# DLRM tower: finer-grained handoffs between PE and ACT in the three MLP layers, reordered layer 1 products, and a new order for the first pair's steps and the weight split

A Trainium2 kernel in raw Bass, reviewed for correctness before it was run.

## The reference

~~~python
import numpy as np
import jax
import jax.numpy as jnp
def _softmax(x, axis=-1):
    return jax.nn.softmax(x, axis=axis)
def _gelu(x):
    return jax.nn.gelu(x, approximate=True)
def _silu(x):
    return jax.nn.silu(x)
def _sigmoid(x):
    return jax.nn.sigmoid(x)
def _layernorm(x, axis=-1, eps=1e-05):
    m = jnp.mean(x, axis=axis, keepdims=True)
    v = jnp.var(x, axis=axis, keepdims=True)
    return (x - m) / jnp.sqrt(v + eps)
def _scatter_add(tgt, idx, src, axis=0):
    return tgt.at[idx].add(src)
def _segment_sum(src, seg, n):
    return jax.ops.segment_sum(src, seg, n)
kernel_name = 'mk_dlrm_tower_d1_rec_r8_ec299b'
def setup_inputs(seed: int=0):
    np.random.seed(seed)
    _w = jnp.asarray
    def _rec_inputs():
        import jax
        import jax.numpy as jnp
        _tk = jax.random.key(seed)
        ids = jnp.stack([jax.random.randint(jax.random.fold_in(_tk, 200 + f), (2048,), 0, v, jnp.int32) for f, v in enumerate([1250, 1250, 1250, 12500, 12500, 12500, 1000, 12500, 125000, 1000, 1000, 1250, 1000, 1250, 1000, 1000, 1000, 12500, 1000, 1250, 1250, 12500, 12500, 12500, 1000, 1000])], axis=1)
        tbl_0 = 0.05 * jax.random.normal(jax.random.fold_in(_tk, 500 + 0), (1250, 128), jnp.float32)
        tbl_1 = 0.05 * jax.random.normal(jax.random.fold_in(_tk, 500 + 1), (1250, 128), jnp.float32)
        tbl_2 = 0.05 * jax.random.normal(jax.random.fold_in(_tk, 500 + 2), (1250, 128), jnp.float32)
        tbl_3 = 0.05 * jax.random.normal(jax.random.fold_in(_tk, 500 + 3), (12500, 128), jnp.float32)
        tbl_4 = 0.05 * jax.random.normal(jax.random.fold_in(_tk, 500 + 4), (12500, 128), jnp.float32)
        tbl_5 = 0.05 * jax.random.normal(jax.random.fold_in(_tk, 500 + 5), (12500, 128), jnp.float32)
        tbl_6 = 0.05 * jax.random.normal(jax.random.fold_in(_tk, 500 + 6), (1000, 128), jnp.float32)
        tbl_7 = 0.05 * jax.random.normal(jax.random.fold_in(_tk, 500 + 7), (12500, 128), jnp.float32)
        tbl_8 = 0.05 * jax.random.normal(jax.random.fold_in(_tk, 500 + 8), (125000, 128), jnp.float32)
        tbl_9 = 0.05 * jax.random.normal(jax.random.fold_in(_tk, 500 + 9), (1000, 128), jnp.float32)
        tbl_10 = 0.05 * jax.random.normal(jax.random.fold_in(_tk, 500 + 10), (1000, 128), jnp.float32)
        tbl_11 = 0.05 * jax.random.normal(jax.random.fold_in(_tk, 500 + 11), (1250, 128), jnp.float32)
        tbl_12 = 0.05 * jax.random.normal(jax.random.fold_in(_tk, 500 + 12), (1000, 128), jnp.float32)
        tbl_13 = 0.05 * jax.random.normal(jax.random.fold_in(_tk, 500 + 13), (1250, 128), jnp.float32)
        tbl_14 = 0.05 * jax.random.normal(jax.random.fold_in(_tk, 500 + 14), (1000, 128), jnp.float32)
        tbl_15 = 0.05 * jax.random.normal(jax.random.fold_in(_tk, 500 + 15), (1000, 128), jnp.float32)
        tbl_16 = 0.05 * jax.random.normal(jax.random.fold_in(_tk, 500 + 16), (1000, 128), jnp.float32)
        tbl_17 = 0.05 * jax.random.normal(jax.random.fold_in(_tk, 500 + 17), (12500, 128), jnp.float32)
        tbl_18 = 0.05 * jax.random.normal(jax.random.fold_in(_tk, 500 + 18), (1000, 128), jnp.float32)
        tbl_19 = 0.05 * jax.random.normal(jax.random.fold_in(_tk, 500 + 19), (1250, 128), jnp.float32)
        tbl_20 = 0.05 * jax.random.normal(jax.random.fold_in(_tk, 500 + 20), (1250, 128), jnp.float32)
        tbl_21 = 0.05 * jax.random.normal(jax.random.fold_in(_tk, 500 + 21), (12500, 128), jnp.float32)
        tbl_22 = 0.05 * jax.random.normal(jax.random.fold_in(_tk, 500 + 22), (12500, 128), jnp.float32)
        tbl_23 = 0.05 * jax.random.normal(jax.random.fold_in(_tk, 500 + 23), (12500, 128), jnp.float32)
        tbl_24 = 0.05 * jax.random.normal(jax.random.fold_in(_tk, 500 + 24), (1000, 128), jnp.float32)
        tbl_25 = 0.05 * jax.random.normal(jax.random.fold_in(_tk, 500 + 25), (1000, 128), jnp.float32)
        _rk = jax.random.fold_in(_tk, 7)
        r_dense_features = -0.000520686 + 1.00062 * jax.random.normal(jax.random.fold_in(_rk, 101), (2048, 128), jnp.float32)
        W_top1 = 0.0405887 * jax.random.normal(jax.random.fold_in(_tk, 801), (607, 512), jnp.float32)
        W_top2 = 0.0441942 * jax.random.normal(jax.random.fold_in(_tk, 802), (512, 256), jnp.float32)
        W_top3 = 0.0625 * jax.random.normal(jax.random.fold_in(_tk, 803), (256, 1), jnp.float32)
        b_top1 = jnp.zeros((512,), jnp.float32)
        b_top2 = jnp.zeros((256,), jnp.float32)
        return (r_dense_features, ids, tbl_0, tbl_1, tbl_2, tbl_3, tbl_4, tbl_5, tbl_6, tbl_7, tbl_8, tbl_9, tbl_10, tbl_11, tbl_12, tbl_13, tbl_14, tbl_15, tbl_16, tbl_17, tbl_18, tbl_19, tbl_20, tbl_21, tbl_22, tbl_23, tbl_24, tbl_25, W_top1, b_top1, W_top2, b_top2, W_top3)
    r_dense_features, ids, tbl_0, tbl_1, tbl_2, tbl_3, tbl_4, tbl_5, tbl_6, tbl_7, tbl_8, tbl_9, tbl_10, tbl_11, tbl_12, tbl_13, tbl_14, tbl_15, tbl_16, tbl_17, tbl_18, tbl_19, tbl_20, tbl_21, tbl_22, tbl_23, tbl_24, tbl_25, W_top1, b_top1, W_top2, b_top2, W_top3 = _rec_inputs()
    def _L0_rec_setup():
        import jax, jax.numpy as jnp
        import numpy as np
        B, F, D = (2048, 26, 128)
        key = jax.random.key(seed)
        k1, k2 = jax.random.split(key)
        dense_features = jax.random.normal(k1, (B, D), dtype=jnp.float32)
        sparse_values = jax.random.normal(k2, (B, F, D), dtype=jnp.float32)
        return {'dense_features': dense_features, 'sparse_values': sparse_values}
    _L0_rec_all = _L0_rec_setup()
    _L0_rec_in = {k: v for k, v in _L0_rec_all.items() if k in ()}
    del _L0_rec_all
    return {'r_dense_features': r_dense_features, 'ids': ids, 'tbl_0': tbl_0, 'tbl_1': tbl_1, 'tbl_2': tbl_2, 'tbl_3': tbl_3, 'tbl_4': tbl_4, 'tbl_5': tbl_5, 'tbl_6': tbl_6, 'tbl_7': tbl_7, 'tbl_8': tbl_8, 'tbl_9': tbl_9, 'tbl_10': tbl_10, 'tbl_11': tbl_11, 'tbl_12': tbl_12, 'tbl_13': tbl_13, 'tbl_14': tbl_14, 'tbl_15': tbl_15, 'tbl_16': tbl_16, 'tbl_17': tbl_17, 'tbl_18': tbl_18, 'tbl_19': tbl_19, 'tbl_20': tbl_20, 'tbl_21': tbl_21, 'tbl_22': tbl_22, 'tbl_23': tbl_23, 'tbl_24': tbl_24, 'tbl_25': tbl_25, 'W_top1': W_top1, 'b_top1': b_top1, 'W_top2': W_top2, 'b_top2': b_top2, 'W_top3': W_top3}
def reference(r_dense_features, ids, tbl_0, tbl_1, tbl_2, tbl_3, tbl_4, tbl_5, tbl_6, tbl_7, tbl_8, tbl_9, tbl_10, tbl_11, tbl_12, tbl_13, tbl_14, tbl_15, tbl_16, tbl_17, tbl_18, tbl_19, tbl_20, tbl_21, tbl_22, tbl_23, tbl_24, tbl_25, W_top1, b_top1, W_top2, b_top2, W_top3):
    import jax
    import jax.numpy as jnp
    def _L0_rec_ref(dense_features, sparse_values):
        import jax, jax.numpy as jnp
        import numpy as np
        B, F, D = (2048, 26, 128)
        sd = jnp.einsum('bfd,bd->bf', sparse_values, dense_features)
        ss = jnp.einsum('bfd,bgd->bfg', sparse_values, sparse_values)
        iu, ju = jnp.triu_indices(F, k=1)
        pairs = ss[:, iu, ju]
        return jnp.concatenate([dense_features, sd, pairs], axis=1)
    e = jnp.stack([tbl_0[ids[:, 0]], tbl_1[ids[:, 1]], tbl_2[ids[:, 2]], tbl_3[ids[:, 3]], tbl_4[ids[:, 4]], tbl_5[ids[:, 5]], tbl_6[ids[:, 6]], tbl_7[ids[:, 7]], tbl_8[ids[:, 8]], tbl_9[ids[:, 9]], tbl_10[ids[:, 10]], tbl_11[ids[:, 11]], tbl_12[ids[:, 12]], tbl_13[ids[:, 13]], tbl_14[ids[:, 14]], tbl_15[ids[:, 15]], tbl_16[ids[:, 16]], tbl_17[ids[:, 17]], tbl_18[ids[:, 18]], tbl_19[ids[:, 19]], tbl_20[ids[:, 20]], tbl_21[ids[:, 21]], tbl_22[ids[:, 22]], tbl_23[ids[:, 23]], tbl_24[ids[:, 24]], tbl_25[ids[:, 25]]], axis=1)
    z = _L0_rec_ref(r_dense_features, e)
    z = z.reshape(z.shape[0], -1)
    h = jnp.concatenate([z, r_dense_features], axis=1)
    h = jnp.maximum(h @ W_top1 + b_top1, 0.0)
    h = jnp.maximum(h @ W_top2 + b_top2, 0.0)
    y = h @ W_top3
    return y
_drawn_inputs = setup_inputs
def setup_inputs(seed=0):
    import zlib
    import numpy as np
    out = dict(_drawn_inputs(seed))
    spreads = {'b_top1': (0.0, 0.1), 'b_top2': (0.0, 0.1)}
    factors = {}
    for name, (base, spread) in spreads.items():
        noise = np.random.default_rng([zlib.crc32(name.encode()), seed]).standard_normal(out[name].shape)
        drawn = base * np.exp(spread * noise) if base else spread * noise
        out[name] = jnp.asarray(drawn.astype(out[name].dtype))
    for name, factor in factors.items():
        out[name] = (out[name] * factor).astype(out[name].dtype)
    return out
~~~

## The kernel before

This version passed the check below.

~~~python
from contextlib import ExitStack
import numpy as np
import concourse.bass as bass
from concourse import mybir
P = 128
QUAD = 32
TILES = 2
CHUNK = 4
GROUP = 4
GROUPS_PER_UNIT = 16
ROWS_AT_MOST = 1024
SLOTS = 4
ON_CHIP = (14, 15, 16, 24, 25)
DMA = 16
CHUNK_VECTORS = [[0, 1, 2, 3], [4, 5, 6, 7], [8, 9, 10, 11], [17, 18, 19, 20], [21, 22, 23], [12, 13, 26]]
DOT_BLOCKS = {0: (0, 1), 1: (2, 3)}
STEPS = [("look up", 2), ("place", 2), ("layer 1", 0), ("build", 4), ("look up", 3), ("place", 3), ("layer 1", 1),
         ("look up", 4), ("place", 4), ("layer 1", 2), ("transpose 0", 0), ("transpose 0", 1), ("layer 1", 3),
         ("transpose 0", 2), ("build next", 0), ("layer 1", 4), ("transpose 0", 3), ("layer 1", 5),
         ("transpose 0", 4), ("transpose 0", 5), ("build next", 1), ("layer 1", 6), ("gram", 0),
         ("transpose 1", 0), ("transpose 1", 1), ("layer 1", 7), ("transpose 1", 2), ("transpose 1", 3),
         ("gram", 1), ("transpose 1", 4), ("transpose 1", 5), ("split", 0), ("layer 2", 0), ("layer 2", 1),
         ("gram", 2), ("look up next", 0), ("gram", 3), ("place next", 0), ("build next", 2), ("split", 1),
         ("layer 2", 2), ("look up next", 1), ("place next", 1), ("build next", 3), ("layer 2", 3), ("layer 3", 0)]
FIRST_STEPS = [("look up", 2), ("place", 2), ("build", 4), ("look up", 3), ("place", 3), ("look up", 4), ("place", 4),
               ("transpose 0", 0), ("transpose 0", 1), ("transpose 0", 2), ("transpose 0", 3), ("transpose 0", 4),
               ("transpose 0", 5), ("gram", 0), ("build next", 0), ("gram", 1), ("build next", 1), ("transpose 1", 0),
               ("transpose 1", 1), ("transpose 1", 2), ("transpose 1", 3), ("transpose 1", 4), ("transpose 1", 5),
               ("split", 0), ("gram", 2), ("look up next", 0), ("gram", 3), ("place next", 0), ("build next", 2),
               ("split", 1), ("look up next", 1), ("place next", 1), ("build next", 3)]
LAST_STEPS = [("look up", 2), ("place", 2), ("layer 1", 0), ("build", 4), ("look up", 3), ("place", 3), ("layer 1", 1),
              ("look up", 4), ("place", 4), ("layer 1", 2), ("transpose 0", 0), ("transpose 0", 1), ("layer 1", 3),
              ("transpose 0", 2), ("layer 1", 4), ("transpose 0", 3), ("layer 1", 5), ("transpose 0", 4),
              ("transpose 0", 5), ("layer 1", 6), ("gram", 0), ("transpose 1", 0), ("transpose 1", 1), ("layer 1", 7),
              ("transpose 1", 2), ("transpose 1", 3), ("gram", 1), ("transpose 1", 4), ("transpose 1", 5), ("split", 0),
              ("layer 2", 0), ("layer 2", 1), ("gram", 2), ("layer 2", 2), ("layer 2", 3), ("gram", 3), ("split", 1),
              ("layer 3", 0)]
SPLIT_WEIGHTS_AFTER = ("transpose 0", 5)
WEIGHT_PARTS = 4
def runs_of(vectors):
    runs = []
    for n, v in enumerate(vectors):
        if runs and v == runs[-1][0] + runs[-1][1]:
            runs[-1][1] += 1
        else:
            runs.append([v, 1, n])
    return runs
def dlrm_tower(nc, table, dense, ids, ids_t, W1, b1, W2, b2, W3, out):
    fp32, fp32r, int32 = mybir.dt.float32, mybir.dt.float32r, mybir.dt.int32
    ALU, ACT = mybir.AluOpType, mybir.ActivationFunctionType
    B, F = ids.shape
    D = dense.shape[1]
    N1, N2 = W2.shape
    V = F + 1
    KT = -(-F // 4)
    last_rows = (F - 4 * (KT - 1)) * QUAD
    NS = P * TILES
    PAIRS = B // NS
    UNITS = P // (GROUP * GROUPS_PER_UNIT)
    C1, C2 = N1 // P, N2 // P
    first_pair_row = D + F
    last_dense_row = first_pair_row + F * (F - 1) // 2
    WEIGHT_DMAS = 6 + (F - 1) + 4
    gathered = [f for f in range(F) if f not in ON_CHIP]
    sources = gathered + [F]
    G, X = len(gathered), len(ON_CHIP)
    TR = table[ON_CHIP[0]].shape[0]
    M = ROWS_AT_MOST // P
    TP = TR // M
    assert all(table[f].shape[0] == TR for f in ON_CHIP) and TP * M == TR
    CHUNKS = len(CHUNK_VECTORS)
    assert sorted(sum(CHUNK_VECTORS, [])) == sources
    ahead = [("look up", n) for kind, n in STEPS if kind == "look up next"]
    fills = ahead + [step for step in STEPS if step[0] in ("look up", "transpose 0", "transpose 1")]
    FILLS = len(fills)
    assert FILLS == X + 2 * CHUNKS
    def fill_no(p, kind, n):
        at = p * FILLS + fills.index(("look up" if kind == "place" else kind, n))
        return at % 2, at // 2
    def last_fill(p, h, b):
        kinds = (f"transpose {h}", "look up")
        return max(fill_no(p, *fill)[1] for fill in fills if fill[0] in kinds and fill_no(p, *fill)[0] == b)
    with ExitStack() as ctx:
        def sb(name, shape, dt=fp32):
            return ctx.enter_context(nc.sbuf_tensor(name, shape, dt))
        def sem(name):
            return ctx.enter_context(nc.semaphore(name))
        ids_sb = sb("ids_sb", [P, SLOTS, F], int32)
        rows = sb("rows", [P, SLOTS, G, D])
        dense_rows = sb("dense_rows", [P, TILES, D])
        ids_wide = sb("ids_wide", [TP, X, NS], int32)
        row_id = sb("row_id", [TP, M], int32)
        onehot = sb("onehot", [TP, 2, M, NS], fp32r)
        table_hi = sb("table_hi", [TP, X, M, D], fp32r)
        table_lo = sb("table_lo", [TP, X, M, D], fp32r)
        vecs = sb("vecs", [D, NS, QUAD])
        dots = sb("dots", [P, KT + 1, NS])
        dots_hi = sb("dots_hi", [P, KT + 1, NS], fp32r)
        dots_lo = sb("dots_lo", [P, KT + 1, NS], fp32r)
        h1 = sb("h1", [P, C1, NS])
        h2 = sb("h2", [P, C2, NS])
        y = sb("y", [QUAD + 1, PAIRS // 2, NS])
        w1_hi = sb("w1_hi", [P, KT + 1, N1], fp32r)
        w1_lo = sb("w1_lo", [P, KT + 1, N1], fp32r)
        w2 = sb("w2", [P, C1, N2])
        w3 = sb("w3", [P, C2])
        bias1 = sb("bias1", [P, C1])
        bias2 = sb("bias2", [P, C2])
        ident = sb("ident", [P, P])
        staging = [place[0:TP].rearrange(flat)[:, s * M * D:(s + 1) * M * D]
                   for place, flat, tables in ((dots, "p k s -> p (k s)", 2), (vecs, "p s v -> p (s v)", X - 2))
                   for s in range(tables)]
        w1 = rows[:, 2:4].rearrange("p s g d -> p (s g d)")[:, 0:(KT + 2) * N1].rearrange("p (k n) -> p k n", n=N1)
        weight_parts = [slice(k, k + (KT + 1) // WEIGHT_PARTS) for k in range(0, KT + 1, (KT + 1) // WEIGHT_PARTS)]
        fill_ps = [ctx.enter_context(nc.psum_tensor(f"fill_ps{b}", [P, CHUNK, P], fp32)) for b in range(2)]
        gram_ps = ctx.enter_context(nc.psum_tensor("gram_ps", [P, GROUPS_PER_UNIT, P], fp32))
        mlp_ps = [ctx.enter_context(nc.psum_tensor(f"mlp_ps{b}", [P, 2, NS], fp32)) for b in range(2)]
        looked_up = [fill_ps[b][:].rearrange("d v s -> d (v s)")[:, 0:NS] for b in range(2)]
        ids_landed = [sem(f"ids_landed{s}") for s in range(SLOTS)]
        dense_landed = [sem(f"dense_landed{h}") for h in range(TILES)]
        rows_landed = [sem(f"rows_landed{s}") for s in range(SLOTS)]
        gathers_begun = sem("gathers_begun")
        ids_wide_landed = sem("ids_wide_landed")
        table_landed = [sem(f"table_landed{x}") for x in range(X)]
        table_hi_ready = sem("table_hi_ready")
        table_lo_ready = sem("table_lo_ready")
        weights_landed = sem("weights_landed")
        w1_zeroed = sem("w1_zeroed")
        w1_summed = sem("w1_summed")
        w1_hi_ready = sem("w1_hi_ready")
        w1_lo_ready = sem("w1_lo_ready")
        ident_zeroed = sem("ident_zeroed")
        ident_ready = sem("ident_ready")
        row_id_ready = sem("row_id_ready")
        pads_zeroed = sem("pads_zeroed")
        onehot_ready = sem("onehot_ready")
        filled = [sem(f"filled{b}") for b in range(2)]
        moved = [sem(f"moved{b}") for b in range(2)]
        gram_ready = sem("gram_ready")
        dots_moved = [sem(f"dots_moved{e}") for e in range(2)]
        split_hi = sem("split_hi")
        split_lo = sem("split_lo")
        dots_padded = sem("dots_padded")
        layer1_ready = sem("layer1_ready")
        h1_ready = sem("h1_ready")
        layer2_ready = sem("layer2_ready")
        h2_ready = sem("h2_ready")
        y_ps_ready = sem("y_ps_ready")
        y_moved = sem("y_moved")
        out_written = sem("out_written")
        ids_of = ids.rearrange("(q s p) f -> q s p f", s=SLOTS, p=P)
        dense_of = dense.rearrange("(i h p) d -> i h p d", h=TILES, p=P)
        def run_pairs(engine, pair):
            pair(0, 0, first=True)
            with engine.Fori(0, PAIRS // 2 - 1) as q:
                pair(q, 1)
                pair(q + 1, 0)
            pair(PAIRS // 2 - 1, 1, last=True)
        def before(q, p):
            return (q, 0) if p else (q - 1, 1)
        def after(q, p):
            return (q + 1, 0) if p else (q, 1)
        def steps(q, p, first, last):
            for kind, n in FIRST_STEPS if first else LAST_STEPS if last else STEPS:
                if kind.startswith("layer"):
                    if not first:
                        yield kind, n, *before(q, p)
                elif kind.endswith("next"):
                    if not last:
                        yield kind[:-5], n, *after(q, p)
                else:
                    yield kind, n, q, p
        def move_fill(copy, b, kind, n):
            if kind == "place":
                return copy(vecs[:, :, ON_CHIP[n]], looked_up[b])
            h = int(kind[-1])
            for f, m, at in runs_of(CHUNK_VECTORS[n]):
                last = copy(vecs[:, h * P:(h + 1) * P, f:f + m].rearrange("d s v -> d v s"), fill_ps[b][:, at:at + m, :])
                if f + m == V:
                    last = copy(dots[:, KT, h * P:(h + 1) * P], fill_ps[b][:, at + m - 1, :])
            return last
        def move_dots(copy, blocks, h, u):
            at = h * P + u * GROUP * GROUPS_PER_UNIT
            for s in blocks:
                for r in range(4):
                    n = len(range(r, F, 4))
                    last = copy(
                        dots[r * QUAD:(r + 1) * QUAD, 0:n, at + s:at + GROUP * GROUPS_PER_UNIT:GROUP]
                        .rearrange("f k g -> f g k"),
                        gram_ps[s * QUAD:(s + 1) * QUAD, :, s * F + r:(s + 1) * F:4])
            return last
        block = ctx.enter_context(nc.Block())
        @block.sync
        def _(sp):
            for s in range(SLOTS):
                sp.dma_start(ids_sb[:, s, :], ids_of[0, s]).then_inc(ids_landed[s], DMA)
                if s < TILES:
                    sp.dma_start(dense_rows[:, s, :], dense_of[0, s]).then_inc(dense_landed[s], DMA)
                if s < 2:
                    sp.dma_start(staging[s], table[ON_CHIP[s]].rearrange("(p m) d -> p (m d)", m=M)).then_inc(table_landed[s], DMA)
            sp.dma_start(ids_wide[:], ids_t[:, 0:NS].partition_broadcast(TP)).then_inc(ids_wide_landed, DMA)
            for x in range(2, X):
                sp.dma_start(staging[x], table[ON_CHIP[x]].rearrange("(p m) d -> p (m d)", m=M)).then_inc(table_landed[x], DMA)
            sp.dma_start(w1[:, KT, :], W1[0:D, :]).then_inc(weights_landed, DMA)
            sp.dma_start(w1[:, KT + 1, :], W1[last_dense_row:last_dense_row + D, :]).then_inc(weights_landed, DMA)
            sp.dma_start(w2[:], W2.rearrange("(c p) n -> p c n", p=P)).then_inc(weights_landed, DMA)
            sp.dma_start(w3[:], W3.rearrange("(c p) o -> p (c o)", p=P), allow_slow_non_contiguous=True).then_inc(weights_landed, DMA)
            sp.dma_start(bias1[:], b1.rearrange("(c p) -> p c", p=P), allow_slow_non_contiguous=True).then_inc(weights_landed, DMA)
            sp.dma_start(bias2[:], b2.rearrange("(c p) -> p c", p=P), allow_slow_non_contiguous=True).then_inc(weights_landed, DMA)
            sp.wait_ge(w1_zeroed, 1)
            row = first_pair_row
            for g in range(F - 1):
                at, n = (g % 4) * QUAD, F - 1 - g
                sp.dma_start(w1[at + g + 1:at + F, g // 4, :], W1[row:row + n, :]).then_inc(weights_landed, DMA)
                row += n
            for r in range(4):
                at, n = r * QUAD + F, len(range(r, F, 4))
                sp.dma_start(w1[at:at + 1, 0:n, :],
                              W1[D + r:D + F:4, :].rearrange("(o k) n -> o k n", o=1)).then_inc(weights_landed, DMA)
            def load_pair(i, p, q_of_slots):
                if q_of_slots is not None:
                    for s in (2 * p, 2 * p + 1):
                        sp.wait_ge(rows_landed[s], q_of_slots * (G * DMA))
                        sp.dma_start(ids_sb[:, s, :], ids_of[bass.ds(q_of_slots, 1), s].rearrange("o p f -> (o p) f")).then_inc(ids_landed[s], DMA)
                sp.wait_ge(onehot_ready, i * X)
                cols = ids_t[:, i * NS:(i + 1) * NS] if isinstance(i, int) else ids_t[:, bass.ds(i * NS, NS)]
                sp.dma_start(ids_wide[:], cols.partition_broadcast(TP)).then_inc(ids_wide_landed, DMA)
                for h in range(TILES):
                    (q, pp) = (0, 0) if isinstance(i, int) else before(q_of_slots, p)
                    b, no = fill_no(pp, f"transpose {h}", CHUNKS - 1)
                    sp.wait_ge(filled[b], q * FILLS + (no + 1))
                    tile = dense_of[i, h] if isinstance(i, int) else dense_of[bass.ds(i, 1), h].rearrange("o p d -> (o p) d")
                    sp.dma_start(dense_rows[:, h, :], tile).then_inc(dense_landed[h], DMA)
            load_pair(1, 1, None)
            with sp.Fori(1, PAIRS // 2) as q:
                for p in range(2):
                    load_pair(2 * q + p, p, q)
            sp.wait_ge(y_moved, PAIRS)
            out_of = out.rearrange("(q p s) o -> p (o q) s", p=2, s=NS)
            for p in range(2):
                sp.dma_start(out_of[p:p + 1], y[p * QUAD:p * QUAD + 1]).then_inc(out_written, DMA)
            sp.wait_ge(out_written, 2 * DMA)
        @block.gpsimd
        def _(pool):
            nc.gpsimd.memset(ident[:], 0.0).then_inc(ident_zeroed, 1)
            pool.wait_ge(ident_zeroed, 1)
            nc.gpsimd.affine_select(out=ident[:], in_=ident[:], compare_op=ALU.not_equal, fill=1.0,
                                    base=0, pattern=[[-1, P]], channel_multiplier=1).then_inc(ident_ready, 1)
            nc.gpsimd.iota(row_id[:], pattern=[[1, M]], base=0, channel_multiplier=M).then_inc(row_id_ready, 1)
            def gather(s):
                for n, f in enumerate(gathered):
                    nc.gpsimd.indirect_dma_start(
                        out=rows[:, s, n, :], out_offset=None, in_=table[f],
                        in_offset=bass.IndirectOffsetOnAxis(ap=ids_sb[:, s, f:f + 1], axis=0),
                    ).then_inc(rows_landed[s], DMA)
            for s in range(SLOTS):
                if s == 2:
                    pool.wait_ge(w1_lo_ready, WEIGHT_PARTS)
                pool.wait_ge(ids_landed[s], DMA)
                gather(s)
            with pool.Fori(1, PAIRS // 2) as q:
                for s in range(SLOTS):
                    pool.wait_ge(ids_landed[s], (q + 1) * DMA)
                    b, no = fill_no(s // 2, f"transpose {s % 2}", CHUNKS - 1)
                    pool.wait_ge(filled[b], (q - 1) * FILLS + (no + 1))
                    pool.sem_inc(gathers_begun, 1)
                    gather(s)
        @block.scalar
        def _(act):
            def copy(out_ap, in_ap):
                return nc.scalar.activation(out_ap, in_ap, ACT.Copy)
            def relu1(q, p, b):
                act.wait_ge(layer1_ready, (2 * q + p) * 2 + (b + 1))
                for c in (2 * b, 2 * b + 1):
                    last = nc.scalar.activation(h1[:, c, :], mlp_ps[b][:, c % 2, :], ACT.Relu, bias=bias1[:, c:c + 1])
                last.then_inc(h1_ready, 1)
            def relu2(q, p):
                act.wait_ge(layer2_ready, 2 * q + (p + 1))
                for m in range(C2):
                    last = nc.scalar.activation(h2[:, m, :], mlp_ps[m][:, 0, :], ACT.Relu, bias=bias2[:, m:m + 1])
                last.then_inc(h2_ready, 1)
            def split(q, p, h):
                for e in range(2):
                    act.wait_ge(dots_moved[e], (2 * q + p) * (TILES * UNITS) + ((h + 1) * UNITS))
                tile = slice(h * P, (h + 1) * P)
                copy(dots_hi[:, :, tile], dots[:, :, tile]).then_inc(split_hi, 1)
            def place(q, p, kind, n):
                b, no = fill_no(p, kind, n)
                if b == 1:
                    act.wait_ge(filled[1], q * FILLS + (no + 1))
                    move_fill(copy, 1, kind, n).then_inc(moved[1], 1)
            def pair(i, h, first=False, last=False):
                for kind, n, q, p in steps(i, h, first, last):
                    if kind.startswith("transpose") or kind == "place":
                        place(q, p, kind, n)
                    elif kind == "gram":
                        act.wait_ge(gram_ready, (2 * q + p) * (TILES * UNITS) + (n + 1))
                        move_dots(copy, DOT_BLOCKS[1], n // UNITS, n % UNITS).then_inc(dots_moved[1], 1)
                    elif kind == "split":
                        split(q, p, n)
                    elif kind == "layer 1" and n % 4 == 3:
                        relu1(q, p, n // 4)
                    elif (kind, n) == ("layer 2", 2 * C2 - 1):
                        relu2(q, p)
                    if first and (kind, n) == SPLIT_WEIGHTS_AFTER:
                        act.wait_ge(w1_summed, 1)
                        for part in weight_parts:
                            copy(w1_hi[:, part], w1[:, part]).then_inc(w1_hi_ready, 1)
            for x in range(X):
                act.wait_ge(table_landed[x], DMA)
                copy(table_hi[:, x].rearrange("p m d -> p (m d)"), staging[x]).then_inc(table_hi_ready, 1)
            act.wait_ge(table_lo_ready, X)
            for _, n in ahead:
                place(0, 0, "place", n)
            run_pairs(act, pair)
            for b in range(2):
                relu1(PAIRS // 2 - 1, 1, b)
            relu2(PAIRS // 2 - 1, 1)
        @block.vector
        def _(dve):
            def build_onehot(q, p, x):
                if x >= 2:
                    b, no = fill_no(p, "look up", x - 2)
                    dve.wait_ge(filled[b], q * FILLS + (no + 1))
                nc.vector.tensor_tensor(
                    onehot[:, x % 2], ids_wide[:, x, :].unsqueeze(1).to_broadcast([TP, M, NS]),
                    row_id[:].unsqueeze(2).to_broadcast([TP, M, NS]), ALU.is_equal).then_inc(onehot_ready, 1)
            def move_y(q, p):
                dve.wait_ge(y_ps_ready, 2 * q + (p + 1))
                to = y[p * QUAD:p * QUAD + 1, q, :] if isinstance(q, int) else \
                    y[p * QUAD:p * QUAD + 1, bass.ds(q, 1), :].rearrange("o q s -> o (q s)")
                nc.vector.tensor_scalar(to, mlp_ps[1][0:1, 1, :], 1.0, None, ALU.mult).then_inc(y_moved, 1)
            def split(q, p, h):
                dve.wait_ge(split_hi, (2 * q + p) * TILES + (h + 1))
                tile = slice(h * P, (h + 1) * P)
                nc.vector.tensor_tensor(dots_lo[:, :, tile], dots[:, :, tile], dots_hi[:, :, tile].bitcast(fp32),
                                        ALU.subtract).then_inc(split_lo, 1)
            def place(q, p, kind, n):
                b, no = fill_no(p, kind, n)
                if b == 0:
                    dve.wait_ge(filled[0], q * FILLS + (no + 1))
                    move_fill(nc.vector.tensor_copy, 0, kind, n).then_inc(moved[0], 1)
            def pair(i, h, first=False, last=False):
                for kind, n, q, p in steps(i, h, first, last):
                    if kind.startswith("transpose") or kind == "place":
                        place(q, p, kind, n)
                    elif kind == "gram":
                        dve.wait_ge(gram_ready, (2 * q + p) * (TILES * UNITS) + (n + 1))
                        move_dots(nc.vector.tensor_copy, DOT_BLOCKS[0], n // UNITS, n % UNITS).then_inc(dots_moved[0], 1)
                    elif kind == "split":
                        split(q, p, n)
                    elif kind == "layer 3":
                        move_y(q, p)
                    elif kind == "build":
                        if n == 0:
                            dve.wait_ge(ids_wide_landed, (2 * q + (p + 1)) * DMA)
                        build_onehot(q, p, n)
                    if first and (kind, n) == SPLIT_WEIGHTS_AFTER:
                        dve.wait_ge(weights_landed, WEIGHT_DMAS * DMA)
                        nc.vector.tensor_tensor(w1[:, KT, :], w1[:, KT, :], w1[:, KT + 1, :], ALU.add).then_inc(w1_summed, 1)
                        for at, part in enumerate(weight_parts):
                            dve.wait_ge(w1_hi_ready, at + 1)
                            nc.vector.tensor_tensor(w1_lo[:, part], w1[:, part], w1_hi[:, part].bitcast(fp32),
                                                    ALU.subtract).then_inc(w1_lo_ready, 1)
            nc.vector.memset(w1[:, 0:KT, :], 0.0).then_inc(w1_zeroed, 1)
            for x in range(X):
                dve.wait_ge(table_hi_ready, x + 1)
                nc.vector.tensor_tensor(table_lo[:, x].rearrange("p m d -> p (m d)"), staging[x],
                                        table_hi[:, x].rearrange("p m d -> p (m d)").bitcast(fp32),
                                        ALU.subtract).then_inc(table_lo_ready, 1)
                if x in (1, 2):
                    if x == 1:
                        dve.wait_ge(row_id_ready, 1)
                        dve.wait_ge(ids_wide_landed, DMA)
                    build_onehot(0, 0, x - 1)
            dve.wait_ge(table_lo_ready, X)
            nc.vector.memset(dots[last_rows:P, KT - 1, :], 0.0).then_inc(dots_padded, 1)
            nc.vector.memset(vecs[:, :, V:QUAD], 0.0).then_inc(pads_zeroed, 1)
            for _, n in ahead:
                place(0, 0, "place", n)
            for x in range(2, 4):
                build_onehot(0, 0, x)
            run_pairs(dve, pair)
            move_y(PAIRS // 2 - 1, 1)
        @block.tensor
        def _(pe):
            def wait_bank(q, p, b, no):
                if not (isinstance(q, int) and q == 0 and no == 0):
                    pe.wait_ge(moved[b], q * FILLS + no)
            def look_up(q, p, x, first):
                b, no = fill_no(p, "look up", x)
                if first:
                    pe.wait_ge(table_lo_ready, x + 1)
                pe.wait_ge(onehot_ready, (2 * q + p) * X + (x + 1))
                wait_bank(q, p, b, no)
                for m in range(M):
                    for part in (table_hi, table_lo):
                        last = nc.tensor.matmul(looked_up[b], part[:, x, m, :], onehot[:, x % 2, m, :],
                                                start=(m == 0 and part is table_hi), stop=(m == M - 1 and part is table_lo))
                last.then_inc(filled[b], 1)
            def transpose(q, p, h, n):
                b, no = fill_no(p, f"transpose {h}", n)
                s = 2 * p + h
                if n == 0:
                    pe.wait_ge(rows_landed[s], (q + 1) * (G * DMA))
                    pe.wait_ge(dense_landed[h], (2 * q + (p + 1)) * DMA)
                wait_bank(q, p, b, no)
                for at, v in enumerate(CHUNK_VECTORS[n]):
                    source = dense_rows[:, h, :] if v == F else rows[:, s, gathered.index(v), :]
                    last = nc.tensor.transpose(fill_ps[b][:, at, :], source, ident[:])
                last.then_inc(filled[b], 1)
            def gram(q, p, n, first):
                h, u = n // UNITS, n % UNITS
                if first and n == 0:
                    pe.wait_ge(pads_zeroed, 1)
                    pe.wait_ge(dots_padded, 1)
                if u == 0:
                    for b in range(2):
                        pe.wait_ge(moved[b], q * FILLS + (last_fill(p, h, b) + 1))
                if not (first and n == 0):
                    for e in range(2):
                        pe.wait_ge(dots_moved[e], (2 * q + p) * (TILES * UNITS) + n)
                for g in range(GROUPS_PER_UNIT):
                    at = h * P + (u * GROUPS_PER_UNIT + g) * GROUP
                    last = nc.tensor.matmul(gram_ps[:, g, 0:GROUP * F].rearrange("p (s g) -> p s g", s=GROUP),
                                            vecs[:, at:at + GROUP, :].rearrange("d s v -> d (s v)"),
                                            vecs[:, at:at + GROUP, 0:F], start=True, stop=True)
                last.then_inc(gram_ready, 1)
            def layer1(q, p, n):
                if n == 0:
                    pe.wait_ge(split_lo, (2 * q + (p + 1)) * TILES)
                c, half = n // 2, (KT + 1) // 2
                to, cols = mlp_ps[c // 2][:, c % 2, :], slice(c * P, (c + 1) * P)
                for k in range(n % 2 * half, KT + 1 if n % 2 else half):
                    for turn, (a, b) in enumerate(((w1_hi, dots_hi), (w1_hi, dots_lo), (w1_lo, dots_hi))):
                        last = nc.tensor.matmul(to, a[:, k, cols], b[:, k, :], start=(k == turn == 0), stop=(k == KT and turn == 2))
                if n % 4 == 3:
                    last.then_inc(layer1_ready, 1)
            def layer2(q, p, n):
                if n == 0:
                    pe.wait_ge(h1_ready, (2 * q + p) * 2 + 2)
                m = n // 2
                for c in range(n % 2 * C1 // 2, (n % 2 + 1) * C1 // 2):
                    last = nc.tensor.matmul(mlp_ps[m][:, 0, :], w2[:, c, m * P:(m + 1) * P], h1[:, c, :],
                                            start=(c == 0), stop=(c == C1 - 1))
                if n == 2 * C2 - 1:
                    last.then_inc(layer2_ready, 1)
            def layer3(q, p):
                pe.wait_ge(h2_ready, 2 * q + (p + 1))
                for m in range(C2):
                    last = nc.tensor.matmul(mlp_ps[1][0:1, 1, :], w3[:, m:m + 1], h2[:, m, :],
                                            start=(m == 0), stop=(m == C2 - 1))
                last.then_inc(y_ps_ready, 1)
            def pair(i, h, first=False, last=False):
                for kind, n, q, p in steps(i, h, first, last):
                    if kind == "look up":
                        look_up(q, p, n, first)
                    elif kind in ("transpose 0", "transpose 1"):
                        transpose(q, p, int(kind[-1]), n)
                    elif kind == "gram":
                        gram(q, p, n, first)
                    elif kind == "layer 1":
                        layer1(q, p, n)
                    elif kind == "layer 2":
                        layer2(q, p, n)
                    elif kind == "layer 3":
                        layer3(q, p)
            pe.wait_ge(ident_ready, 1)
            for _, n in ahead:
                look_up(0, 0, n, True)
            run_pairs(pe, pair)
            pe.wait_ge(y_moved, PAIRS - 1)
            for n in range(2 * C1):
                layer1(PAIRS // 2 - 1, 1, n)
            for n in range(2 * C2):
                layer2(PAIRS // 2 - 1, 1, n)
            layer3(PAIRS // 2 - 1, 1)
def kernel(**inputs):
    import concourse.bacc as bacc
    from concourse.bass_utils import run_bass_kernel_spmd
    nc = bacc.Bacc("TRN2", target_bir_lowering=False, num_devices=1)
    inputs["ids_t"] = np.asarray(inputs["ids"]).T[list(ON_CHIP)]
    arrays, aps = {}, {}
    for name, a in inputs.items():
        a = np.ascontiguousarray(a)
        arrays[f"in_{name}"] = a
        aps[name] = nc.dram_tensor(f"in_{name}", a.shape, mybir.dt.from_np(a.dtype), kind="ExternalInput").ap()
    B, F = inputs["ids"].shape
    out = nc.dram_tensor("out_y", (B, 1), mybir.dt.float32, kind="ExternalOutput").ap()
    dlrm_tower(nc, [aps[f"tbl_{f}"] for f in range(F)], aps["r_dense_features"], aps["ids"], aps["ids_t"],
               aps["W_top1"], aps["b_top1"], aps["W_top2"], aps["b_top2"], aps["W_top3"], out)
    return run_bass_kernel_spmd(nc, [arrays], core_ids=[0]).results[0]["out_y"]
~~~

## The change

The change shortens the waits between the tensor and scalar engines in the MLP. Layer 1 starts once `dots_hi` is ready and leaves the `dots_lo` products for its second half. Layer 2 starts on the first half of `h1`, and the second ReLU and layer 3 proceed one 128-column block at a time. The first pair's steps are reordered so that the first gram comes before the `W_top1` split, which then overlaps with the remaining work.

~~~diff
--- before.py
+++ after.py
@@ -23,20 +23,20 @@
          ("gram", 2), ("look up next", 0), ("gram", 3), ("place next", 0), ("build next", 2), ("split", 1),
          ("layer 2", 2), ("look up next", 1), ("place next", 1), ("build next", 3), ("layer 2", 3), ("layer 3", 0)]
 FIRST_STEPS = [("look up", 2), ("place", 2), ("build", 4), ("look up", 3), ("place", 3), ("look up", 4), ("place", 4),
                ("transpose 0", 0), ("transpose 0", 1), ("transpose 0", 2), ("transpose 0", 3), ("transpose 0", 4),
-               ("transpose 0", 5), ("gram", 0), ("build next", 0), ("gram", 1), ("build next", 1), ("transpose 1", 0),
-               ("transpose 1", 1), ("transpose 1", 2), ("transpose 1", 3), ("transpose 1", 4), ("transpose 1", 5),
-               ("split", 0), ("gram", 2), ("look up next", 0), ("gram", 3), ("place next", 0), ("build next", 2),
+               ("transpose 0", 5), ("build next", 0), ("gram", 0), ("gram", 1), ("transpose 1", 0), ("transpose 1", 1),
+               ("transpose 1", 2), ("transpose 1", 3), ("transpose 1", 4), ("transpose 1", 5), ("split", 0),
+               ("build next", 1), ("gram", 2), ("look up next", 0), ("gram", 3), ("place next", 0), ("build next", 2),
                ("split", 1), ("look up next", 1), ("place next", 1), ("build next", 3)]
 LAST_STEPS = [("look up", 2), ("place", 2), ("layer 1", 0), ("build", 4), ("look up", 3), ("place", 3), ("layer 1", 1),
               ("look up", 4), ("place", 4), ("layer 1", 2), ("transpose 0", 0), ("transpose 0", 1), ("layer 1", 3),
               ("transpose 0", 2), ("layer 1", 4), ("transpose 0", 3), ("layer 1", 5), ("transpose 0", 4),
               ("transpose 0", 5), ("layer 1", 6), ("gram", 0), ("transpose 1", 0), ("transpose 1", 1), ("layer 1", 7),
               ("transpose 1", 2), ("transpose 1", 3), ("gram", 1), ("transpose 1", 4), ("transpose 1", 5), ("split", 0),
               ("layer 2", 0), ("layer 2", 1), ("gram", 2), ("layer 2", 2), ("layer 2", 3), ("gram", 3), ("split", 1),
               ("layer 3", 0)]
-SPLIT_WEIGHTS_AFTER = ("transpose 0", 5)
+SPLIT_WEIGHTS_AFTER = ("gram", 0)
 WEIGHT_PARTS = 4
 def runs_of(vectors):
     runs = []
     for n, v in enumerate(vectors):
@@ -273,13 +273,11 @@
                 act.wait_ge(layer1_ready, (2 * q + p) * 2 + (b + 1))
                 for c in (2 * b, 2 * b + 1):
                     last = nc.scalar.activation(h1[:, c, :], mlp_ps[b][:, c % 2, :], ACT.Relu, bias=bias1[:, c:c + 1])
                 last.then_inc(h1_ready, 1)
-            def relu2(q, p):
-                act.wait_ge(layer2_ready, 2 * q + (p + 1))
-                for m in range(C2):
-                    last = nc.scalar.activation(h2[:, m, :], mlp_ps[m][:, 0, :], ACT.Relu, bias=bias2[:, m:m + 1])
-                last.then_inc(h2_ready, 1)
+            def relu2(q, p, m):
+                act.wait_ge(layer2_ready, (2 * q + p) * C2 + (m + 1))
+                nc.scalar.activation(h2[:, m, :], mlp_ps[m][:, 0, :], ACT.Relu, bias=bias2[:, m:m + 1]).then_inc(h2_ready, 1)
             def split(q, p, h):
                 for e in range(2):
                     act.wait_ge(dots_moved[e], (2 * q + p) * (TILES * UNITS) + ((h + 1) * UNITS))
                 tile = slice(h * P, (h + 1) * P)
@@ -299,10 +297,10 @@
                     elif kind == "split":
                         split(q, p, n)
                     elif kind == "layer 1" and n % 4 == 3:
                         relu1(q, p, n // 4)
-                    elif (kind, n) == ("layer 2", 2 * C2 - 1):
-                        relu2(q, p)
+                    elif kind == "layer 2" and n % 2:
+                        relu2(q, p, n // 2)
                     if first and (kind, n) == SPLIT_WEIGHTS_AFTER:
                         act.wait_ge(w1_summed, 1)
                         for part in weight_parts:
                             copy(w1_hi[:, part], w1[:, part]).then_inc(w1_hi_ready, 1)
@@ -314,9 +312,10 @@
                 place(0, 0, "place", n)
             run_pairs(act, pair)
             for b in range(2):
                 relu1(PAIRS // 2 - 1, 1, b)
-            relu2(PAIRS // 2 - 1, 1)
+            for m in range(C2):
+                relu2(PAIRS // 2 - 1, 1, m)
         @block.vector
         def _(dve):
             def build_onehot(q, p, x):
                 if x >= 2:
@@ -425,30 +424,32 @@
                     last = nc.tensor.matmul(gram_ps[:, g, 0:GROUP * F].rearrange("p (s g) -> p s g", s=GROUP),
                                             vecs[:, at:at + GROUP, :].rearrange("d s v -> d (s v)"),
                                             vecs[:, at:at + GROUP, 0:F], start=True, stop=True)
                 last.then_inc(gram_ready, 1)
+            products = [(w, dots_hi, k) for w in (w1_hi, w1_lo) for k in range(KT + 1)] + [(w1_hi, dots_lo, k) for k in range(KT + 1)]
             def layer1(q, p, n):
                 if n == 0:
+                    pe.wait_ge(split_hi, (2 * q + (p + 1)) * TILES)
+                if n == 1:
                     pe.wait_ge(split_lo, (2 * q + (p + 1)) * TILES)
-                c, half = n // 2, (KT + 1) // 2
-                to, cols = mlp_ps[c // 2][:, c % 2, :], slice(c * P, (c + 1) * P)
-                for k in range(n % 2 * half, KT + 1 if n % 2 else half):
-                    for turn, (a, b) in enumerate(((w1_hi, dots_hi), (w1_hi, dots_lo), (w1_lo, dots_hi))):
-                        last = nc.tensor.matmul(to, a[:, k, cols], b[:, k, :], start=(k == turn == 0), stop=(k == KT and turn == 2))
+                c, half = n // 2, len(products) // 2
+                for w, d, k in products[half:] if n % 2 else products[:half]:
+                    last = nc.tensor.matmul(mlp_ps[c // 2][:, c % 2, :], w[:, k, c * P:(c + 1) * P], d[:, k, :],
+                                            start=((w, d, k) == products[0]), stop=((w, d, k) == products[-1]))
                 if n % 4 == 3:
                     last.then_inc(layer1_ready, 1)
             def layer2(q, p, n):
-                if n == 0:
-                    pe.wait_ge(h1_ready, (2 * q + p) * 2 + 2)
+                if n < 2:
+                    pe.wait_ge(h1_ready, (2 * q + p) * 2 + (n + 1))
                 m = n // 2
                 for c in range(n % 2 * C1 // 2, (n % 2 + 1) * C1 // 2):
                     last = nc.tensor.matmul(mlp_ps[m][:, 0, :], w2[:, c, m * P:(m + 1) * P], h1[:, c, :],
                                             start=(c == 0), stop=(c == C1 - 1))
-                if n == 2 * C2 - 1:
+                if n % 2:
                     last.then_inc(layer2_ready, 1)
             def layer3(q, p):
-                pe.wait_ge(h2_ready, 2 * q + (p + 1))
                 for m in range(C2):
+                    pe.wait_ge(h2_ready, (2 * q + p) * C2 + (m + 1))
                     last = nc.tensor.matmul(mlp_ps[1][0:1, 1, :], w3[:, m:m + 1], h2[:, m, :],
                                             start=(m == 0), stop=(m == C2 - 1))
                 last.then_inc(y_ps_ready, 1)
             def pair(i, h, first=False, last=False):
~~~

## The check

The check is the build for the chip, then a run in the instruction-level simulator with its race detector on. The run must end, and the outputs must be finite and agree with the reference within bounds. The ways it can end:

A. it passes
B. a data race: two accesses to the same memory (SBUF, PSUM or DRAM) that nothing orders, a PSUM bank conflict among them
C. a semaphore race: a wait that different increments can meet, or an increment or clear that is not ordered with a wait and can change what the wait sees
D. deadlock or hang: instructions wait on each other for ever, whether the build finds the cycle, the simulator stops, or the run times out
E. NaN or inf turns up in an output or on the way
F. wrong values: finite, but they differ from the reference by more than the check allows
G. a read of memory that was never written or still holds another tile's data, or an access out of bounds
H. the build refuses the kernel: no space, an operand or instruction that the hardware rules do not allow, or a check of the builder such as low-precision accumulation
I. the chip stops the program with an error

## The review, before the run

**Semaphore counts.**
- `layer2_ready` now rises on `n % 2`, so twice per pair. `relu2` waits for `(2 * q + p) * C2 + (m + 1)`, which matches.
- `h2_ready` rises once per `m`, and layer 3 waits for the same count.
- `h1_ready` still rises twice per pair. Layer 2 `n=0` waits for +1 and reads `h1` blocks 0 and 1; `n=1` waits for +2 and reads blocks 2 and 3. Safe.
- The tails on ACT and PE issue matching calls.

**Layer 1 products.** There are 24 products, 12 per half.
- The first half is `w1_hi*dots_hi` for 8 values of k, then `w1_lo*dots_hi` for k 0..3. `dots_lo` appears only in the second half, after the `split_lo` wait at `n == 1`.
- `start` and `stop` each match one tuple, so no term is lost.
- `w1_lo` in `n=0` no longer has the `split_lo` wait before it. DVE finishes the weight split before its gram 1 `move_dots`. ACT's `split` waits for `dots_moved[0] >= 2`, and PE waits for `split_hi`. The chain holds.
- Reuse of `dots_hi` and `dots_lo`: ACT reaches the next `split` only after `relu1(…, 1)` has waited for the last layer 1 matmul, and DVE's split waits for `split_hi`. Safe.
- `dots[:, KT]` is overwritten after `transpose 0`, which PE issues after layer 1 `n=1`, so the old DVE split is done.

**First pair.**
- `build next 0` needs `ids_wide_landed >= 32`. SP issues that load after `onehot_ready >= 5`, met by `build 4`. No cycle.
- One-hot slots 0 and 1 are free, because DVE's bank 0 placement of look up 4 comes earlier.
- Look up next 0 and 1 need `onehot_ready` 6 and 7, and both builds precede them.
- `gram 1` needs `dots_moved >= 1` on both engines, and both moves come before the weight split. No deadlock.
- Slots 2 and 3 of `rows`, which hold `w1`, are still guarded by `w1_lo_ready`.

**PSUM banks of the MLP.** Each `mlp_ps[b]` is `[P, 2, 256]` fp32, or 2048 bytes per partition: exactly one bank.
- `relu1(0)` on bank 0 runs against layer 1 c=2,3 on bank 1. Safe.
- Layer 2 `n=0` writes bank 0 after `relu1(0)`; in the tail `relu1(1)` may still be reading bank 1. Safe.
- `relu2(…, 0)` reads bank 0 while layer 2 `m=1` writes bank 1. Safe.
- `move_y` against the next pair's layer 1 c=2: look up 4 waits for `build 4`, which DVE runs after `move_y`. Safe.

**Least trusted place: layer 3 against `relu2(…, 1)`.** `relu2` with m=1 reads `mlp_ps[1][:, 0, :]`. Layer 3 writes `mlp_ps[1][0:1, 1, :]`. The bytes are disjoint, but the bank is the same and so is quadrant 0.

The old code waited once for the whole of `h2`, which put both ReLU reads before any layer 3 matmul. Now the first layer 3 matmul waits only for `(2 * q + p) * C2 + 1`, which `relu2(…, 0)` supplies.

For MLP pair 0, run in the first loop trip, `h2_ready` is already 1 when `("layer 2", 3)` ends. That step raises `layer2_ready` to 2 and releases ACT's read of bank 1. In `STEPS`, `("layer 3", 0)` follows at once, and its wait for 1 has passed. PE writes bank 1 while ACT reads it, and nothing orders the two. Only the m=1 matmul waits for 2, which is too late.

`LAST_STEPS` puts gram 3 between, but its waits concern `dots_moved`, which ACT raises for gram 2 before `relu2(…, 1)`. The tail has the same hole.

The Trainium skill's page "PSUM — Partial Sum Buffer" says two engines on one bank and quadrant collide even at disjoint columns. A bank-level race check should report this; a byte-level one would let it pass.

**Numerics.** The same three products are summed in another order, which is harmless.

Chances: A 12%, B 81%, C 1%, D 2%, E 0.5%, F 1%, G 0.5%, H 1.5%, I 0.5%.

Forecast: B

## The result

The version failed with a data race.

~~~text
PsumBankConflict: PSUM bank conflict (core 0): Activation READ(mlp_ps1) and the earlier PE WRITE(mlp_ps1) both use PSUM bank 7, partitions 0-31, and nothing orders them: the earlier instruction is PE instruction #513 and engine Activation is only synchronized with PE instructions through #512. Two engines may not access one 2048-byte PSUM bank within the same 32-partition quadrant at the same time, reads included and whether or not their bytes overlap (here partitions 0-0 on PE and 0-127 on Activation): the bank is one single-ported RAM per partition and the hardware does not arbitrate. On trn2 the NEFF runs to completion and NRT reports TRAINIUM_NC_ERROR_TYPE_PSUM_COLLISION (NRT_EXEC_COMPLETED_WITH_ERR, code 1004), a colliding read can return corrupted data and a colliding Activation or DVE write is mostly dropped; measured for every pairing of a PE write, an Activation read or write and a DVE read or write in one block, clean across quadrants and across banks. Order the two with a semaphore wait, or put them on different banks. (neuron-cc's scheduler fences such pairs, in a pass concourse does not run; Tile serializes the accesses to each PSUM bank.)
Prior Instruction I-2232 :  PE Matmult wait:S[h2_ready]>=R[PE_tmp_2127] out=[dt.float32@mlp_ps1_set+256:[[512, 1], [1, 256]]] in=[dt.float32@h2_set:[[512, 128], [1, 256]], dt.float32@w3_set:[[2, 128], [1, 1]]] start_tensor_calc=True stop_tensor_calc=False tile_size=(128, 32) tile_position=(0, 0) 
Current Instruction I-953 : ACT Activation wait:S[layer2_ready]>=R[Activation_tmp_888] out=[dt.float32@h2_set+256:[[512, 128], [1, 256]]] in=[dt.float32@mlp_ps1_set:[[512, 128], [1, 256]], dt.float32@bias2_set+1:[[2, 128], [1, 1]], 1, 0] func=ActivationFunctionType.Relu  update:S[h2_ready]++1
~~~

## The repair

A later version passed the same check. Against the failing version:

~~~diff
--- before.py
+++ after.py
@@ -447,8 +447,8 @@
                 if n % 2:
                     last.then_inc(layer2_ready, 1)
             def layer3(q, p):
+                pe.wait_ge(h2_ready, (2 * q + p) * C2 + C2)
                 for m in range(C2):
-                    pe.wait_ge(h2_ready, (2 * q + p) * C2 + (m + 1))
                     last = nc.tensor.matmul(mlp_ps[1][0:1, 1, :], w3[:, m:m + 1], h2[:, m, :],
                                             start=(m == 0), stop=(m == C2 - 1))
                 last.then_inc(y_ps_ready, 1)
~~~

## Why

**The lines.** Each `mlp_ps[b]` is `[P, 2, NS]` fp32 with `NS` = 256, which is 2 × 256 × 4 = 2048 bytes per partition, exactly one PSUM bank. In the order of allocation, `fill_ps` takes two banks, `gram_ps` four (16 × 128 × 4 = 8192 bytes) and `mlp_ps` the last two. So `mlp_ps[1]` is bank 7, the bank the message names.

Two uses share that bank:
- The second half of `relu2` reads `mlp_ps[m][:, 0, :]` with m = 1: columns 0–255 on all 128 partitions.
- Layer 3 writes `mlp_ps[1][0:1, 1, :]`: columns 256–511 on partition 0.

The bytes never overlap, but both touch quadrant 0 of bank 7.

**How the order was lost.** Before the change, ACT raised `h2_ready` once, after both reads of `relu2`, and `layer3` waited for that before its first matmul. The change made ACT raise `h2_ready` after each block. It also moved the wait into the loop as `pe.wait_ge(h2_ready, (2 * q + p) * C2 + (m + 1))`. For m = 0 that asks only for the increment of `relu2(…, 0)`, which reads bank 6.

`h2_ready` is the only thing that could hold PE back from bank 7 until ACT's read ends, and the m = 0 wait does not reach that far. In `STEPS`, `("layer 2", 3)` and `("layer 3", 0)` are neighbours. The last matmul of layer 2 raises `layer2_ready` and lets ACT read bank 7. PE's next matmul writes bank 7 and needs only the earlier increment. The wait for m = 1 comes one matmul late.

**The message fits.**
- The PE instruction has output `mlp_ps1_set+256` and inputs `h2_set` and `w3_set` without offset, with start true and stop false. That is layer 3, m = 0.
- The ACT instruction reads `mlp_ps1_set` and writes `h2_set+256` with `bias2_set+1`. That is `relu2`, m = 1.
- ACT is synchronized through PE #512 and the write is #513. This agrees with #512 being the matmul that raised `layer2_ready`.
- Both waits compare with registers, so the pair lies inside the `Fori` body. PE issues 220 matmuls and transposes before the loop and 292 more in the first half of the first trip up to the end of layer 2, 512 in all. If the numbering counts these, #513 is layer 3's first matmul in the first trip.

**The repair.** It waits once, before both matmuls: `pe.wait_ge(h2_ready, (2 * q + p) * C2 + C2)`. ACT alone raises `h2_ready`, in program order. The full count therefore means that both reads of this pair have completed before PE writes bank 7. That is a real ordering, and it covers the loop, `LAST_STEPS` and the tail, since all call the same `layer3`. The removed per-block wait is subsumed by the larger one. The price is the overlap of layer 3's first matmul with the second ReLU.

**What did not need mending.** The repaired version passed with these unchanged: the reordered `products`, the `split_hi`/`split_lo` waits, layer 2's waits on `h1_ready`, `relu2` per block, `FIRST_STEPS` and `SPLIT_WEIGHTS_AFTER`. The per-block increments of `h2_ready` are harmless once the waiter asks for both.

**Not settled.** How often the two accesses would overlap in time is not shown. ACT may arrive late enough that the matmul has finished. Writing layer 3 to another bank might keep the overlap, but it would need its own ordering against `move_y` and the next layer 1; not run.

## On a chip

It can do harm if the two accesses overlap in time: the "PSUM" page of the Trainium skill reports, measured on trn2, that a PE write against a ScalarE read in one bank and quadrant raises `PSUM_COLLISION` even at disjoint columns, the run ending with status 1004 and colliding reads returning mostly wrong data. Here the bad data would enter the second block of `h2` and so the output. That the overlap occurs in this kernel's real timing is not shown.

## The review in hindsight

The review was right about the class, the pair of instructions and the mechanism. The deciding step was to look past the bytes: "The bytes are disjoint, but the bank is the same and so is quadrant 0." It then compared what each wait reaches: the first layer 3 matmul "waits only for `(2 * q + p) * C2 + 1`, which `relu2(…, 0)` supplies", and "Only the m=1 matmul waits for 2, which is too late."

It sized the bank first (2048 bytes per partition) and cleared four other MLP pairings bank by bank before it came to this one. It also set the new wait against what the old single wait had ordered, and so found the second job of that wait. Its one reservation, that a byte-level check would let the pair pass, is answered by the message: "reads included and whether or not their bytes overlap".

## What to carry to other kernels

When one wait is split into several finer ones, list everything the coarse wait ordered, the release of the destination's bank as well as the data it handed over. For each PSUM write, check which engines may still be reading or writing the same 2 KiB bank in the same 32-partition quadrant, even at other columns. The first write into a shared bank and quadrant must wait for every earlier access to it by another engine, whichever block of input that write consumes.
